# A change to a kernel

A Trainium2 kernel in Tile for eight cores. Each change is traced through the code before it is run; then its result is given, and at the end why.

## The kernel

This version passes the check below.

~~~python
import numpy as np
import ml_dtypes
import concourse.bass as bass
from concourse import mybir
F = mybir.dt.float32
B = mybir.dt.bfloat16
AF = mybir.ActivationFunctionType
OP = mybir.AluOpType
AX = mybir.AxisListType
NL, H, T, C = 6, 16, 128, 128
INNER, DI = 1024, 341
LN2 = 0.6931471805599453
ISC = float(1.0 / np.sqrt(128 / 16))
def input_shard_spec():
    ax = ("core_a", "core_b", "hbm")
    return {"x": (ax, None, None), "ctx_1024": (ax, None, None)}
def _tables():
    f = np.arange(32, dtype=np.float64)
    inv_freq = 1.0 / 10000.0 ** (2 * f / 64)
    t = np.arange(T, dtype=np.float64)
    ang = inv_freq[:, None] * t[None, :]
    base = (2 * f + 0.4 * 64) / (1.4 * 64)
    sc = base[:, None] ** ((t[None, :] - 64) / 16.0)
    cos, sin = np.cos(ang), np.sin(ang)
    cq, sq, ck, sk = 8 * cos * sc, 8 * sin * sc, cos / sc, sin / sc
    tab = np.stack([cq, ck, sq, sk], 1)
    tab = np.tile(tab, (4, 1, 1)).astype(np.float32)
    i = np.arange(T)
    ok = (i[None, :] >= i[:, None]) & (i[None, :] <= i[:, None] + 32)
    mask = np.where(ok, 0.0, -1e30).astype(np.float32)
    ident = np.eye(128, dtype=np.float32)
    cent = (np.eye(128) - 1.0 / 128).astype(np.float32)
    ones = np.full((128, 128), 1.0 / 128, np.float32)
    sel = np.zeros((128, 4), np.float32)
    sel[np.arange(128), np.arange(128) // 32] = 1
    cb = np.concatenate([ident, cent, ones, sel, mask], 1).astype(ml_dtypes.bfloat16)
    return tab, cb, ident
HOP = {"pe": 0.20, "dve": 0.14, "act": 0.15, "pool": 0.14}
TBL = 1.28
def pe(cols, n=1):
    return cols / 2050.0 + 0.003 * n
def vps(n):
    return 0.065 + 0.00104 * n
def vbf(n):
    return 0.065 + 0.00052 * n
def ac(n):
    return 0.06 + 0.000833 * n
def po_(n):
    return 0.11 + 0.00208 * n
TB = {"LDG": -0.66, "R": 0.5, "S": -1.3, "T": -0.3, "X": -1.36, "XA": -1.1, "XF": -3.22, "av": 1.97, "ex": -0.86, "exF": 4.55, "exa": -1.63, "exb": -3.37, "fin": -0.14, "fl": 0.7, "ge": -1.24, "h": 2.14, "hb": -4.11, "hh": 4.97, "kr": -2.66, "ln": 3.87, "lnF": 2.72, "lna": -0.0, "lnb": -3.16, "lnc": 0.91, "ltab": 0.5, "mine": 6.0, "mk": 3.16, "mx": -3.46, "o": 3.57, "oT": -1.28, "pT": -5.4, "pc": 5.27, "pf": 5.84, "pln": 2.09, "pm": 5.22, "pn": -6.83, "pox": -1.05, "pqs": -4.42, "proj": -3.56, "pt": -1.85, "ptp": 2.13, "pv": -1.06, "pvF": 1.39, "qk": -3.39, "qks": -2.41, "qv": -3.8, "qvT": -0.92, "qvb": -0.02, "rc": 3.98, "sqF": -0.2, "ss": -1.45, "st": -0.25, "sx": 1.31, "tT": -2.41, "tg": 2.76, "tge": 0.62, "tr": 2.6, "v": -4.97, "va": -0.14, "wo": 2.53, "wqvT": -1.67, "wqvTc": 6.01, "x1T": -4.73, "x1b": 2.44, "xgF": 9.55, "xn": -3.05, "xnF": 5.28, "xsA": 2.04, "xsAb": -3.52, "xsAt": -2.1, "xsFb": 3.94, "xsFt": 2.22, "y": 0.03, "y2b": -3.55, "yx": -5.57}
PEN = {"XA.act": 0.71, "XA.dve": 0.98, "XF.act": 0.01, "XF.dve": 0.22, "kr.dve": 0.12, "kr.pool": -0.32, "mine.act": 0.77, "mine.dve": 0.29, "p.dve": -0.78, "p.pool": -0.46, "qk.act": -0.48, "qk.dve": -0.92, "qvT.act": -0.79, "qvT.dve": 0.44, "sq.act": 1.02, "sq.dve": 0.57, "sq.pool": 0.41, "va.act": -0.42, "va.dve": -0.21, "xgF.dve": 1.04, "xgF.pool": 0.91, "xsAb.act": -0.85, "xsAb.dve": -0.35, "xsAt.act": -0.83, "xsAt.dve": 0.92, "xsFb.act": -0.93, "xsFb.dve": 0.1, "xsFt.act": -0.71, "xsFt.dve": 0.34}
class Op:
    __slots__ = ("eng", "fn", "deps", "table", "alloc", "bias", "idx", "bl", "succ", "start", "end", "on", "uses", "name", "rel", "key", "pen")
class Sched:
    def __init__(self, banks=7):
        self.ops, self.lastw, self.readers = [], {}, {}
        self.banks = banks
        self.tiles = {}
        self.avail = {}
    def op(self, name, eng, reads, writes, fn, table=None, alloc=None, bias=0.0):
        o = Op()
        o.name, o.eng, o.fn, o.table, o.alloc, o.bias = name, eng, fn, table, alloc, bias
        o.deps, o.succ, o.idx = {}, [], len(self.ops)
        o.key = name.rstrip("0123456789")
        o.bias += TB.get(o.key, 0.0)
        o.pen = {e: PEN.get(o.key + "." + e, 0.0) for e in eng}
        o.rel = max([self.avail.get(r, 0.0) for r in reads], default=0.0)
        for r in reads:
            if r in self.lastw:
                o.deps[self.lastw[r].idx] = 1
            self.readers.setdefault(r, []).append(o)
        for w in writes:
            for q in self.readers.get(w, []):
                if q is not o:
                    o.deps[q.idx] = 1
            if w in self.lastw:
                o.deps[self.lastw[w].idx] = 1
            self.lastw[w] = o
            self.readers[w] = []
        o.uses = [r for r in list(reads) + list(writes) if r in self.tiles or r == alloc]
        if alloc is not None:
            self.tiles[alloc] = [0, None]
            o.uses = list(dict.fromkeys(o.uses + [alloc]))
        o.uses = list(dict.fromkeys(o.uses))
        for t in o.uses:
            self.tiles[t][0] += 1
        o.deps = list(o.deps)
        self.ops.append(o)
        return o
    def run(self):
        ops = self.ops
        for o in ops:
            for d in o.deps:
                ops[d].succ.append(o)
        for o in reversed(ops):
            c = min(o.eng.values())
            o.bl = c + max([s.bl + 0.15 for s in o.succ], default=0.0)
        indeg = [len(o.deps) for o in ops]
        ready = [o for o in ops if not indeg[o.idx]]
        free = {"pe": 0.0, "dve": 0.0, "act": 0.0, "pool": 0.0}
        bank_free = {i: 0.0 for i in range(self.banks)}
        left = {t: v[0] for t, v in self.tiles.items()}
        where, lastuse, last = {}, {}, {}
        tstate, pending = "e", 0
        order = []
        n = len(ops)
        done = 0
        self.busy = {k: 0.0 for k in free}
        while done < n:
            best = None
            cand = []
            for o in ready:
                if o.alloc is not None and not bank_free:
                    continue
                for e, c in o.eng.items():
                    if e == "act":
                        if o.table == "e" and tstate == "g":
                            continue
                        if o.table == "g" and tstate != "g":
                            continue
                    est = max(free[e], o.rel)
                    for t in o.uses:
                        u = last.get(t)
                        if u is not None and u[1] != e and u[0] + HOP[u[1]] > est:
                            est = u[0] + HOP[u[1]]
                    for d in o.deps:
                        q = ops[d]
                        t = q.end + (0.0 if (q.on == e == "pe") else HOP[q.on])
                        if t > est:
                            est = t
                    if o.alloc is not None:
                        t = min(bank_free.values())
                        if t > est:
                            est = t
                    cand.append((est, e, c, o))
            if not cand:
                raise RuntimeError("schedule stuck")
            per = {}
            for x in cand:
                k = x[3].idx
                if k not in per or x[0] + x[2] + x[3].pen[x[1]] < per[k][0] + per[k][2] + x[3].pen[per[k][1]]:
                    per[k] = x
            tmin = min(x[0] for x in per.values())
            pick = max((x for x in per.values() if x[0] <= tmin + 0.02), key=lambda x: (x[3].bl + x[3].bias, -x[3].idx))
            est, e, c, o = pick
            if o.table == "LDG":
                pending += 1
                c = TBL if tstate != "g" else 0.0
                o.uses = o.uses
                o.name = "LDG" if c else "NOP"
                tstate = "g"
            o.start, o.end, o.on = est, est + c, e
            free[e] = o.end
            self.busy[e] += c
            if o.alloc is not None:
                b = min(bank_free, key=lambda i: bank_free[i])
                del bank_free[b]
                where[o.alloc] = b
                self.tiles[o.alloc][1] = b
                lastuse[o.alloc] = 0.0
            for t in o.uses:
                left[t] -= 1
                last[t] = (o.end, e)
                lastuse[t] = max(lastuse[t], o.end + HOP[e])
                if left[t] == 0:
                    bank_free[where[t]] = lastuse[t]
            order.append(o)
            if o.table == "g":
                pending -= 1
                if pending == 0:
                    order.append("LDE")
                    free["act"] += TBL
                    self.busy["act"] += TBL
                    tstate = "e"
            ready.remove(o)
            for s in o.succ:
                indeg[s.idx] -= 1
                if not indeg[s.idx]:
                    ready.append(s)
            done += 1
        self.order = order
        return max(o.end for o in ops)
GRP = 2
MKG = 2
BIAS1 = -9.28
AVAIL = {"x_tok": 2.7, "ctx": 3.0, "wqv": 3.3, "brow": 4.0, "gg": 5.0, "qsr": 7.0, "tab": 8.0, "wqkv0": 9.0, "maskt": 12, "lnr": 13, "b1r": 14, "w10": 15, "wo0": 13, "w20": 17}
for _l in range(1, NL):
    for _k, _n in enumerate(("wqkv", "wo", "w1", "w2")):
        AVAIL[f"{_n}{_l}"] = 17 + 7 * (_l - 1) + 3 + _k
def program(S, E):
    def x_attn(b):
        n = f"{b}"
        o = S.op
        o("st6" + n, {"dve": 0.27}, ["x_tok"], ["mv" + n], lambda e: E.bn(b))
        o("lna" + n, {"act": 0.19}, ["mv" + n], ["lta" + n], lambda e: E.ln_a(b), table="e")
        o("exa" + n, {"act": 0.10}, ["lta" + n], ["rs" + n], lambda e: E.ex_a(b), table="e")
        o("xn0" + n, {"dve": 0.22}, ["rs" + n, "mv" + n, "x_tok"], ["xn0" + n], lambda e: E.xn0(b))
        p = "p_t" + n
        o("tr" + n, {"pe": pe(384, 3)}, ["xn0" + n, "x_tok", "ctx"], [p], lambda e: E.tr0(b), alloc=p)
        o("tT" + n, {"dve": 0.27}, [p], ["tT" + n], lambda e: E.tT(b))
        p2 = "p_q" + n
        o("qvb" + n, {"pe": pe(512, 4)}, ["brow", "mv" + n], [p2], lambda e: E.qvb(b), alloc=p2)
        o("qv" + n, {"pe": pe(384, 3)}, ["tT" + n, "wqvT"], [p2], lambda e: E.qv(b))
        o("qvT" + n, {"dve": 0.47, "act": 0.4}, [p2], ["qvT" + n], lambda e: E.qvT(b, e))
        p3 = "p_s" + n
        o("sx" + n, {"pe": pe(128)}, ["qvT" + n], [p3], lambda e: E.sx(b), alloc=p3)
        o("mx" + n, {"dve": 0.40}, [p3], ["nms" + n], lambda e: E.mx(b))
        o("ex" + n, {"act": 0.34}, [p3, "nms" + n], ["pe" + n], lambda e: E.exx(b), table="e")
        o("pn" + n, {"dve": 0.35}, ["pe" + n], ["pn" + n], lambda e: E.pn(b))
        p4 = "p_p" + n
        o("ptp" + n, {"pe": pe(128)}, ["pn" + n], [p4], lambda e: E.ptp(b), alloc=p4)
        o("pT" + n, {"dve": 0.13}, [p4], ["pT" + n], lambda e: E.pT(b))
        p5 = "p_o" + n
        o("pox" + n, {"pe": pe(128)}, ["pT" + n, "qvT" + n], [p5], lambda e: E.pox(b), alloc=p5)
        o("x1b" + n, {"dve": 0.26}, [p5, "tg", "tT" + n], ["x1b" + n], lambda e: E.x1b(b))
        o("x1T" + n, {"dve": 0.26}, [p5, "tg", "tT" + n], ["x1T" + n], lambda e: E.x1T(b))
        p6 = "p_m" + n
        o("pm" + n, {"pe": pe(128)}, ["x1b" + n], [p6], lambda e: E.pm(b), alloc=p6)
        o("sq0" + n, {"act": 0.17}, [p6], ["sq0" + n], lambda e: E.sq0(b))
        o("pv0" + n, {"pe": pe(128)}, ["sq0" + n], [p6], lambda e: E.pv0(b))
        o("lnb" + n, {"act": 0.25}, [p6], ["ltb" + n], lambda e: E.ln_b(b), table="e")
        o("exb" + n, {"act": 0.20}, ["ltb" + n], ["rstd0" + n], lambda e: E.ex_b(b), table="e")
        o("xsA0" + n, {"dve": 0.40}, ["rstd0" + n, p6], ["xsAt" + n, "xsAb" + n], lambda e: E.xs0(b))
        o("X0" + n, {"dve": 0.20}, ["rstd0" + n, p6], ["X" + n], lambda e: E.X0(b))
    def front(b, l):
        n = f"{b}"
        o = S.op
        bi = BIAS1 if b else 0.0
        pu = f"_{l}_{n}"
        for g in range(4):
            G = f"{g}{n}"
            p = f"pqk{g}" + pu
            o("proj" + G, {"pe": pe(512, 16)}, ["xsAt" + n, "xsAb" + n, f"wqkv{l}"], [p], lambda e, g=g, p=p: E.proj(b, l, g, p), alloc=p, bias=bi)
            o("qk" + G, {"act": ac(512), "dve": vps(512)}, [p], ["qk" + G], lambda e, g=g, p=p: E.qk(b, g, p, e), bias=bi)
            o("sq" + G, {"dve": vbf(512), "pool": po_(512), "act": 0.53}, ["qk" + G], ["sq" + G], lambda e, g=g: E.sq(b, g, e), bias=bi)
        ng = E.grp
        for g0 in range(0, 4, ng):
            G = f"{g0}{n}"
            p2 = f"ss{g0}" + pu
            for g in range(g0, g0 + ng):
                o(f"ss{g}{n}", {"pe": pe(70)}, [f"sq{g}{n}"], [p2], lambda e, g=g, p=p2: E.ss(b, g, p), alloc=p2 if g == g0 else None, bias=bi)
            o("fl" + G, {"dve": 0.08}, [p2], ["fl" + G], lambda e, g=g0, p=p2: E.fl(b, g, p), bias=bi)
            o("ln" + G, {"act": 0.11}, ["fl" + G], ["lt" + G], lambda e, g=g0: E.ln_c(b, g), table="e", bias=bi)
            o("ex" + G, {"act": 0.20}, ["lt" + G], ["rr" + G], lambda e, g=g0: E.ex_c(b, g), table="e", bias=bi)
        for hf in range(2):
            p = f"pv{hf}" + pu
            o(f"v{hf}" + n, {"pe": pe(512)}, ["xsAt" + n, "xsAb" + n, f"wqkv{l}"], [p], lambda e, h=hf, p=p: E.vproj(b, l, h, p), alloc=p, bias=bi)
            o(f"va{hf}" + n, {"act": ac(512), "dve": vps(512)}, [p], [f"va{l % 2}{hf}" + n], lambda e, h=hf, p=p: E.va(b, l, h, p, e), bias=bi)
        for g in range(4):
            G = f"{g}{n}"
            p = f"R{g}" + pu
            o("R" + G, {"pe": pe(256, 8)}, [f"rr{g - g % E.grp}{n}"], [p], lambda e, g=g, p=p: E.R(b, g, p), alloc=p, bias=bi)
            o("t0" + G, {"dve": vbf(512)}, [p, "qk" + G], [f"t0{G}"], lambda e, g=g, p=p: E.t0(b, g, p), bias=bi)
            for k in range(2):
                o(f"p12{k}" + G, {"dve": vbf(512), "pool": po_(512)}, [f"t0{G}", f"ltab{l}"], [f"p12{k}" + G], lambda e, g=g, k=k: E.p12(b, l, g, k, e), bias=bi)
            for s in range(2):
                o(f"kr{s}" + G, {"pool": po_(128), "dve": 0.2}, ["p121" + G], [f"kr{s}" + G], lambda e, g=g, s=s: E.kr(b, g, s, e), bias=bi)
    def back(b, l):
        n = f"{b}"
        o = S.op
        bi = BIAS1 if b else 0.0
        pu = f"_{l}_{n}"
        for r in range(4):
            p = f"st{r}" + pu
            o(f"mk{r}" + n, {"pe": pe(512)}, [f"t0{MKG}{n}", "maskt"], [p], lambda e, r=r, p=p: E.mask(p), alloc=p, bias=bi)
        sts = [f"st{r}" + pu for r in range(4)]
        for g in range(4):
            o(f"S{g}" + n, {"pe": pe(512, 16)}, [f"{t}{g}{n}" for t in ("p120", "kr0", "kr1")], sts, lambda e, g=g: E.scores(b, g, sts), bias=bi)
        for r in range(4):
            G = f"{r}{n}"
            p = f"st{r}" + pu
            o("pt" + G, {"act": ac(512)}, [p], ["pt" + G], lambda e, r=r, p=p: E.expo(b, r, p), table="e", bias=bi)
            p2 = f"po{r}" + pu
            o("av" + G, {"pe": pe(260, 4)}, ["pt" + G, f"va{l % 2}{r // 2}{n}"], [p2], lambda e, r=r, p=p2: E.av(b, l, r, p), alloc=p2, bias=bi)
            o("rc" + G, {"dve": 0.09}, [p2], ["rc" + G], lambda e, r=r, p=p2: E.rc(b, l, r, p), bias=bi)
            o("o" + G, {"dve": vps(256)}, [p2, "rc" + G], ["o" + G], lambda e, r=r, p=p2: E.o(b, l, r, p), bias=bi)
            p3 = f"pot{r}" + pu
            o("T" + G, {"pe": pe(256, 2)}, ["o" + G], [p3], lambda e, r=r, p=p3: E.trans(b, r, p), alloc=p3, bias=bi)
            o("oT" + G, {"dve": 0.20, "act": ac(256)}, [p3], ["oT" + G], lambda e, r=r, p=p3: E.oT(b, r, p, e), bias=bi)
        py = "py" + pu
        o("yx" + n, {"pe": pe(512)}, ["oT0" + n, "X" + n], [py], lambda e: E.yx(b, py), alloc=py, bias=bi)
        for r in range(4):
            o(f"wo{r}" + n, {"pe": pe(256, 2)}, [f"oT{r}" + n, f"wo{l}"], [py], lambda e, r=r: E.wo(b, l, r, py), bias=bi)
        cp = {"act": 0.17, "dve": 0.2}
        o("xsFt" + n, cp, [py], ["xsFt" + n], lambda e: E.xst(b, py, 0, e), bias=bi)
        o("xsFb" + n, cp, [py], ["xsFb" + n], lambda e: E.xsb(b, py, 0, e), bias=bi)
        o("XF" + n, cp, [py], ["X" + n], lambda e: E.xres(b, py, e), bias=bi - 3)
        pc = "pc" + pu
        o("pc" + n, {"pe": pe(128)}, ["xsFt" + n, "xsFb" + n], [pc], lambda e: E.pc(b, pc), alloc=pc, bias=bi)
        o("sqF" + n, {"act": 0.16}, [pc], ["sqF" + n], lambda e: E.sqF(b, pc), bias=bi)
        o("pvF" + n, {"pe": pe(128)}, ["sqF" + n], [pc], lambda e: E.pvF(b, pc), bias=bi)
        o("lnF" + n, {"act": 0.25}, [pc], ["ltF" + n], lambda e: E.lnF(b, pc), table="e", bias=bi)
        o("exF" + n, {"act": 0.20}, ["ltF" + n], ["rsF" + n], lambda e: E.exF(b), table="e", bias=bi)
        o("LDG", {"act": TBL}, ["rsF" + n], ["gtab" + n], None, table="LDG", bias=bi)
        o("xnF" + n, {"dve": 0.20}, [pc, "rsF" + n], ["xn2" + n], lambda e: E.xnF(b, pc), bias=bi)
        o("xgF" + n, {"dve": 0.10, "pool": 0.25}, ["xn2" + n, "lnconst"], ["xnF" + n], lambda e: E.xgF(b, l, e), bias=bi)
        ph = [f"ph{k}" + pu for k in range(2)]
        for k in (1, 0):
            o(f"hb{k}" + n, {"pe": pe(384, 3)}, ["b1r", "xsFt" + n], [ph[k]], lambda e, k=k: E.hbias(l, k, ph[k]), alloc=ph[k], bias=bi)
            o(f"h{k}" + n, {"pe": pe(384, 3)}, ["xnF" + n, f"w1{l}"], [ph[k]], lambda e, k=k: E.h(b, l, k, ph[k]), bias=bi)
        o("ge" + n, {"act": 0.37}, [ph[1], "gtab" + n], ["ge" + n], lambda e: E.ge(b, ph[1]), table="g", bias=bi + 5)
        o("hh" + n, {"dve": 0.47}, [ph[0], "ge" + n], ["hh" + n], lambda e: E.hh(b, ph[0]), bias=bi)
        p2 = "py2" + pu
        o("y2b" + n, {"pe": pe(640)}, ["xnF" + n, "X" + n, "lnconst"], [p2], lambda e: E.y2b(b, l, p2), alloc=p2, bias=bi)
        o("y2" + n, {"pe": pe(384, 3)}, ["hh" + n, f"w2{l}"], [p2], lambda e: E.y2(b, l, p2), bias=bi)
        if l < NL - 1:
            o("xsAt" + n, cp, [p2], ["xsAt" + n], lambda e: E.xst(b, p2, 1, e), bias=bi)
            o("xsAb" + n, cp, [p2], ["xsAb" + n], lambda e: E.xsb(b, p2, 1, e), bias=bi)
            o("XA" + n, cp, [p2], ["X" + n], lambda e: E.xres(b, p2, e), bias=bi - 3)
        else:
            o("fin" + n, {"dve": 0.27}, [p2, "x1T" + n, "tg"], ["fin" + n], lambda e: E.fin(b, p2))
    def final(b):
        n = f"{b}"
        p = "pf" + n
        S.op("pf" + n, {"pe": pe(512)}, ["fin" + n], [p], lambda e: E.pf(b, p), alloc=p)
        S.op("mine" + n, {"act": 0.2, "dve": 0.2}, [p], ["mine" + n], lambda e: E.mine(b, p, e))
    o = S.op
    S.avail.update(AVAIL)
    o("wqvT", {"pe": pe(256, 2)}, ["wqv"], ["p_w"], lambda e: E.pw(), alloc="p_w")
    o("wqvTc", {"dve": 0.2}, ["p_w"], ["wqvT"], lambda e: E.wqvTc())
    o("tge", {"act": 0.1}, ["gg"], ["tge"], lambda e: E.tge(), table="e")
    o("tg", {"dve": 0.4}, ["tge"], ["tg"], lambda e: E.tg())
    o("pqs", {"pe": pe(64)}, ["qsr"], ["p_qs"], lambda e: E.pqs(), alloc="p_qs")
    o("qks", {"dve": 0.1}, ["p_qs"], ["qks"], lambda e: E.qks())
    o("pln", {"pe": pe(64)}, ["lnr"], ["p_ln"], lambda e: E.pln(), alloc="p_ln")
    o("lnc", {"dve": 0.17}, ["p_ln"], ["lnconst"], lambda e: E.lnc())
    x_attn(0)
    x_attn(1)
    for l in range(NL):
        for k in range(4):
            o(f"ltab{l}", {"pool": 0.57}, ["qks", "tab"], [f"ltab{l}"] if k == 3 else [f"ltab{l}{k}"], lambda e, l=l, k=k: E.ltab(l, k))
            S.lastw[f"ltab{l}"] = S.ops[-1]
    for l in range(NL):
        for b in range(2):
            front(b, l)
        for b in range(2):
            back(b, l)
    for b in range(2):
        final(b)
def kernel(tc, ins, outs):
    nc = tc.nc
    out = outs[0]
    tab_np, cb_np, id_np = _tables()
    tab_d = nc.inline_tensor(tab_np.reshape(128, 512), name="ropetab")
    cb_d = nc.inline_tensor(cb_np, name="constb")
    idf_d = nc.inline_tensor(id_np, name="identf")
    from contextlib import ExitStack
    es = ExitStack()
    with es:
        P = es.enter_context(tc.sbuf_pool(name="pers", bufs=1))
        PS = es.enter_context(tc.psum_pool(name="ps", bufs=1))
        dma = nc.sync.dma_start
        x_tok = P.tile([128, 2, 128], B, name="x_tok")
        ctx_tok = P.tile([128, 2, 128], B, name="ctx_tok")
        cb = P.tile([128, 388], B, name="cb")
        idf = P.tile([128, 128], F, name="idf")
        tab = P.tile([128, 2, 2, 128], F, name="tab")
        wqv = P.tile([128, 2, 128], B, name="wqv")
        gg = P.tile([128, 2], B, name="gg")
        brow = P.tile([1, 3, 128], B, name="brow")
        qsr = P.tile([12, 2, 4, 32], B, name="qsr")
        lnr = P.tile([12, 128], B, name="lnr")
        b1r = P.tile([1, NL, 2, 384], B, name="b1r")
        b2r = P.tile([1, NL, 128], B, name="b2r")
        maskt = P.tile([128, 128], B, name="maskt")
        wqkv = [P.tile([128, 3072], B, name=f"wqkv{l}") for l in range(NL)]
        wo = [P.tile([128, 8, 128], B, name=f"wo{l}") for l in range(NL)]
        w1 = [P.tile([128, 2, 384], B, name=f"w1{l}") for l in range(NL)]
        w2 = [P.tile([128, 3, 128], B, name=f"w2{l}") for l in range(NL)]
        dma(out=x_tok[:], in_=ins["x"][:, :, :].rearrange("b t c -> t b c"))
        nc.scalar.dma_start(out=cb[:], in_=cb_d[:, 0:388])
        dma(out=ctx_tok[:], in_=ins["ctx_1024"][:, :, :].rearrange("b t c -> t b c"))
        nc.scalar.dma_start(out=wqv[:, 0, :], in_=ins["L0_xattn_Wq"][:, :])
        dma(out=wqv[:, 1, :], in_=ins["L0_xattn_Wv"][:, :])
        for k, n in enumerate(["L0_xattn_bq", "L0_xattn_qk_b", "L0_xattn_bv"]):
            nc.gpsimd.dma_start(out=brow[:, k, :], in_=ins[n][:].unsqueeze(0))
        for k, n in enumerate(["g_xattn", "g_ffn"]):
            nc.gpsimd.dma_start(out=gg[:, k : k + 1], in_=ins[n][:].unsqueeze(0).broadcast_to((128, 1)))
        for k, n in enumerate(["L0_ffn_q_scale", "L0_ffn_k_scale"]):
            for r in range(4):
                (nc.scalar.dma_start if r % 2 else dma)(out=qsr[6 * k : 6 * k + 6, :, r, :], in_=ins[n][:, :].rearrange("l (s f) -> l s f", s=2))
        dma(out=tab[:].rearrange("p a b c -> p (a b c)"), in_=tab_d[:, :])
        nc.gpsimd.memset(b1r[:, :, :, DI:384], 0.0)
        for l in range(NL):
            dma(out=wqkv[l][:], in_=ins["L0_ffn_Wqkv"][l, :, :])
            if l == 0:
                dma(out=maskt[:], in_=cb_d[:, 388:516])
                dma(out=lnr[0:6, :], in_=ins["L0_ffn_ln_g"][:, :])
                dma(out=lnr[6:12, :], in_=ins["L0_ffn_ln_b"][:, :])
                for k in range(2):
                    dma(out=b1r[:, :, k, 0:DI], in_=ins["L0_ffn_b1"][:, k * DI : (k + 1) * DI].unsqueeze(0))
                dma(out=b2r[:], in_=ins["L0_ffn_b2"][:, :].unsqueeze(0))
            dma(out=wo[l][:], in_=ins["L0_ffn_Wo"][l, :, :].rearrange("(k p) c -> p k c", p=128))
            nc.gpsimd.memset(w1[l][:, :, DI:384], 0.0)
            dma(out=w1[l][:, :, 0:DI], in_=ins["L0_ffn_W1"][l, :, :].rearrange("c (k d) -> c k d", k=2))
            dma(out=w2[l][:, 0:2, :], in_=ins["L0_ffn_W2"][l, 0:256, :].rearrange("(k p) c -> p k c", p=128))
            dma(out=w2[l][0 : DI - 256, 2, :], in_=ins["L0_ffn_W2"][l, 256:DI, :])
            if l == 0:
                dma(out=idf[:], in_=idf_d[:, :])
        idb = cb[:, 0:128]
        cent = cb[:, 128:256]
        onesb = cb[:, 256:384]
        sel = cb[:, 384:388]
        maskb = maskt[:]
        onerow = P.tile([1, 128], B, name="onerow")
        nc.vector.memset(onerow[:], 1.0)
        epsc = P.tile([128, 2], F, name="epsc")
        nc.vector.memset(epsc[:, 0:1], 1e-5)
        nc.vector.memset(epsc[:, 1:2], 9 * LN2)
        tge_t = P.tile([128, 2], F, name="tge")
        tg_t = P.tile([128, 2], F, name="tg")
        wqvT_t = P.tile([128, 2, 128], B, name="wqvT")
        qks_t = P.tile([128, 2, 2, 12], B, name="qks")
        lngb = P.tile([128, 12], F, name="lngb")
        ltab_t = [P.tile([128, 2, 4, 128], B, name=f"ltab{l}") for l in range(NL)]
        def pt2(shape, dt, name):
            return [P.tile(shape, dt, name=f"{name}{b}") for b in range(2)]
        def pt24(shape, dt, name):
            return [[P.tile(shape, dt, name=f"{name}{b}{g}") for g in range(4)] for b in range(2)]
        x1T_t = pt2([128, 128], F, "x1T")
        X_t = pt2([128, 128], F, "X")
        xsA = pt2([128, 128], B, "xsA")
        xsF = pt2([128, 128], B, "xsF")
        vaug = [[P.tile([128, 16, 66], B, name=f"va{b}{i}") for i in range(2)] for b in range(2)]
        for b in range(2):
            nc.gpsimd.memset(xsA[b][:], 0.0)
            nc.gpsimd.memset(xsF[b][:], 0.0)
            for i in range(2):
                nc.gpsimd.memset(vaug[b][i][:, :, 64:65], 1.0)
        mine_t = P.tile([128, 2, 128], B, name="mine")
        stats = P.tile([128, NL, 2, 4, 4], F, name="stats")
        st6 = pt2([128, 6], F, "st6")
        mv = pt2([128, 2], F, "mv")
        sc1 = pt2([128, 8], F, "sc1")
        xn0_t = pt2([128, 128], B, "xn0")
        tT_t = pt2([128, 3, 128], B, "tT")
        qvT_t = pt2([128, 3, 128], B, "qvT")
        pe_t = pt2([128, 128], B, "pe")
        pn_t = pt2([128, 128], B, "pn")
        pT_t = pt2([128, 128], B, "pT")
        x1b_t = pt2([128, 128], B, "x1b")
        sqa = pt2([128, 128], B, "sqa")
        ltF_t = pt2([128, 128], F, "ltF")
        rsF_t = pt2([128, 128], F, "rsF")
        xn2_t = pt2([128, 128], B, "xn2")
        xnF_t = pt2([128, 128], B, "xnF")
        ge_t = pt2([128, 3, 128], B, "ge")
        hh_t = pt2([128, 3, 128], B, "hh")
        oTa = pt2([128, 8, 128], B, "oTa")
        qk_t = pt24([128, 2, 2, 128], B, "qk")
        sq_t = pt24([128, 2, 2, 128], B, "sq")
        fl_t = pt2([128, 4, 8], F, "fl")
        lt_t = pt2([128, 4, 8], F, "lt")
        rr_t = pt2([128, 4, 8], B, "rr")
        t0_t = pt24([128, 4, 128], B, "t0")
        p12_t = pt24([128, 2, 4, 128], B, "p12")
        kr_t = pt24([128, 2, 128], B, "kr")
        pts_t = pt24([128, 4, 128], B, "pts")
        o_t = pt24([128, 4, 64], B, "o")
        mm = nc.tensor.matmul
        tt = nc.vector.tensor_tensor
        act = nc.scalar.activation
        V = nc.vector
        ENG = {"dve": nc.vector, "pool": nc.gpsimd}
        def copy(e, dst, src):
            if e == "act":
                return nc.scalar.copy(dst, src)
            return ENG[e].tensor_copy(dst, src)
        live = {}
        bank_of = {}
        def al(name, shape, dt=F):
            t = PS.tile(shape, dt, name=name, tag=f"bank{bank_of[name]}")
            live[name] = t
            return t
        class E:
            pairs = False
            nb = 2
            grp = GRP
            def pw(self):
                t = al("p_w", [128, 2, 128], B)
                for k in range(2):
                    nc.tensor.transpose(t[:, k, :], wqv[:, k, :], idb)
            def wqvTc(self):
                V.tensor_copy(wqvT_t[:], live["p_w"][:])
            def tge(self):
                act(tge_t[:], gg[:], AF.Exp, scale=2.0)
            def tg(self):
                V.tensor_scalar(tge_t[:], tge_t[:], 1.0, None, OP.add)
                V.reciprocal(tge_t[:], tge_t[:])
                V.tensor_scalar(tg_t[:], tge_t[:], -2.0, 1.0, OP.mult, OP.add)
            def pqs(self):
                t = al("p_qs", [128, 2, 12])
                for s in range(2):
                    mm(t[:, s, :], qsr[:, s, :, :].rearrange("p r f -> p (r f)"), idb[0:12, 0:12], start=True, stop=True)
            def qks(self):
                V.tensor_copy(qks_t[:, 0], live["p_qs"][:])
                V.tensor_copy(qks_t[:, 1, 0], live["p_qs"][:, 0])
                V.tensor_scalar(qks_t[:, 1, 1], live["p_qs"][:, 1], -1.0, None, OP.mult)
            def pln(self):
                nc.tensor.transpose(al("p_ln", [128, 12], B)[:], lnr[:], idb[0:12, 0:12])
            def lnc(self):
                V.tensor_copy(lngb[:], live["p_ln"][:])
            def ltab(self, l, i):
                s, k = i // 2, i % 2
                nc.gpsimd.tensor_tensor(
                    ltab_t[l][:, s, 2 * k : 2 * k + 2, :],
                    tab[:, s, k, :].unsqueeze(1).broadcast_to((128, 2, 128)),
                    qks_t[:, s, :, 6 * k + l : 6 * k + l + 1].broadcast_to((128, 2, 128)),
                    OP.mult,
                )
            def bn(self, b):
                V.bn_stats(st6[b][:], x_tok[:, b, :])
                V.bn_aggr(mv[b][:], st6[b][:])
            def ln_a(self, b):
                act(sc1[b][:, 0:1], mv[b][:, 1:2], AF.Ln, bias=epsc[:, 0:1])
            def ex_a(self, b):
                act(sc1[b][:, 1:2], sc1[b][:, 0:1], AF.Exp, scale=-0.5)
            def xn0(self, b):
                V.tensor_scalar(xn0_t[b][:], x_tok[:, b, :], mv[b][:, 0:1], sc1[b][:, 1:2], OP.subtract, OP.mult)
            def tr0(self, b):
                t = al(f"p_t{b}", [128, 3, 128], B)
                nc.tensor.transpose(t[:, 1, :], ctx_tok[:, b, :], idb)
                nc.tensor.transpose(t[:, 0, :], x_tok[:, b, :], idb)
                nc.tensor.transpose(t[:, 2, :], xn0_t[b][:], idb)
            def tT(self, b):
                V.tensor_copy(tT_t[b][:], live[f"p_t{b}"][:])
            def qvb(self, b):
                t = al(f"p_q{b}", [128, 3, 128])
                mm(t[:, 0, :], brow[:, 0, :], onerow[:], start=True, stop=False)
                mm(t[:, 0, :], brow[:, 1, :], onerow[:], start=False, stop=False)
                mm(t[:, 1, :], brow[:, 2, :], onerow[:], start=False, stop=False)
                mm(t[:, 2, :], onerow[:], brow[:, 2, :], start=False, stop=False)
            def qv(self, b):
                t, tT = live[f"p_q{b}"], tT_t[b]
                mm(t[:, 0, :], wqvT_t[:, 0, :], tT[:, 2, :], start=False, stop=False)
                mm(t[:, 1, :], wqvT_t[:, 1, :], tT[:, 1, :], start=False, stop=False)
                mm(t[:, 2, :], tT[:, 1, :], wqvT_t[:, 1, :], start=False, stop=True)
            def qvT(self, b, e):
                copy(e, qvT_t[b][:], live[f"p_q{b}"][:])
            def sx(self, b):
                mm(al(f"p_s{b}", [128, 128])[:], qvT_t[b][:, 0, :], qvT_t[b][:, 1, :], start=True, stop=True)
            def mx(self, b):
                V.reduce_max(sc1[b][:, 2:3], live[f"p_s{b}"][:], axis=AX.X)
                V.tensor_scalar(sc1[b][:, 3:4], sc1[b][:, 2:3], -ISC, None, OP.mult)
            def exx(self, b):
                act(pe_t[b][:], live[f"p_s{b}"][:], AF.Exp, scale=ISC, bias=sc1[b][:, 3:4], accum_out=sc1[b][:, 4:5])
            def pn(self, b):
                V.reciprocal(sc1[b][:, 5:6], sc1[b][:, 4:5])
                V.tensor_scalar(pn_t[b][:], pe_t[b][:], sc1[b][:, 5:6], None, OP.mult)
            def ptp(self, b):
                nc.tensor.transpose(al(f"p_p{b}", [128, 128], B)[:], pn_t[b][:], idb)
            def pT(self, b):
                V.tensor_copy(pT_t[b][:], live[f"p_p{b}"][:])
            def pox(self, b):
                mm(al(f"p_o{b}", [128, 128])[:], qvT_t[b][:, 2, :], pT_t[b][:], start=True, stop=True)
            def x1b(self, b):
                V.scalar_tensor_tensor(x1b_t[b][:], live[f"p_o{b}"][:], tg_t[:, 0:1], tT_t[b][:, 0, :], OP.mult, OP.add)
            def x1T(self, b):
                V.scalar_tensor_tensor(x1T_t[b][:], live[f"p_o{b}"][:], tg_t[:, 0:1], tT_t[b][:, 0, :], OP.mult, OP.add)
            def pm(self, b):
                mm(al(f"p_m{b}", [128, 2, 128])[:, 0, :], cent, x1b_t[b][:], start=True, stop=True)
            def sq0(self, b):
                act(sqa[b][:], live[f"p_m{b}"][:, 0, :], AF.Square)
            def pv0(self, b):
                mm(live[f"p_m{b}"][:, 1, :], onesb, sqa[b][:], start=True, stop=True)
            def ln_b(self, b):
                act(ltF_t[b][:], live[f"p_m{b}"][:, 1, :], AF.Ln, bias=epsc[:, 0:1])
            def ex_b(self, b):
                act(rsF_t[b][:], ltF_t[b][:], AF.Exp, scale=-0.5)
            def xs0(self, b):
                d, r = live[f"p_m{b}"][:, 0, :], rsF_t[b]
                tt(xsA[b][0:64, :], d[0:64, :], r[0:64, :], OP.mult)
                tt(xsA[b][64:128, 1:128], d[64:128, 0:127], r[64:128, 0:127], OP.mult)
            def X0(self, b):
                tt(X_t[b][:], live[f"p_m{b}"][:, 0, :], rsF_t[b][:], OP.mult)
            def proj(self, b, l, g, p):
                t = al(p, [128, 2, 2, 128])
                for k in range(2):
                    for s in range(2):
                        for r in range(4):
                            o = 1024 * k + 64 * (4 * r + g) + 32 * s
                            mm(t[32 * r : 32 * r + 32, k, s, :], wqkv[l][:, o : o + 32], xsA[b][:], start=True, stop=True)
            def qk(self, b, g, p, e):
                copy(e, qk_t[b][g][:], live[p][:])
            def sq(self, b, g, e):
                if e == "act":
                    act(sq_t[b][g][:], qk_t[b][g][:], AF.Square)
                else:
                    ENG[e].tensor_tensor(sq_t[b][g][:], qk_t[b][g][:], qk_t[b][g][:], OP.mult)
            def ss(self, b, g, p):
                t = al(p, [128, GRP, 8]) if g % GRP == 0 else live[p]
                for k in range(2):
                    for s in range(2):
                        mm(t[:, g % GRP, 4 * k : 4 * k + 4], sq_t[b][g][:, k, s, :], sel, start=(s == 0), stop=(s == 1))
            def fl(self, b, g, p):
                V.tensor_scalar(fl_t[b][:, g : g + GRP, :], live[p][:], 1e-24, None, OP.max)
            def ln_c(self, b, g):
                act(lt_t[b][:, g : g + GRP, :], fl_t[b][:, g : g + GRP, :], AF.Ln, scale=float(2**18))
            def ex_c(self, b, g):
                act(rr_t[b][:, g : g + GRP, :], lt_t[b][:, g : g + GRP, :], AF.Exp, scale=-0.5, bias=epsc[:, 1:2])
            def vproj(self, b, l, h, p):
                t = al(p, [128, 8, 64])
                mm(t[:].rearrange("p a b -> p (a b)"), xsA[b][:], wqkv[l][:, 2048 + 512 * h : 2560 + 512 * h], start=True, stop=True)
            def va(self, b, l, h, p, e):
                copy(e, vaug[b][l % 2][:, 8 * h : 8 * h + 8, 0:64], live[p][:])
            def R(self, b, g, p):
                t, rr = al(p, [128, 2, 128], B), rr_t[b][:, g, :]
                for k in range(2):
                    for r in range(4):
                        nc.tensor.transpose(t[32 * r : 32 * r + 32, k, :], rr[:, 4 * k + r : 4 * k + r + 1].broadcast_to((128, 32)), idb)
            def t0(self, b, g, p):
                tt(t0_t[b][g][:].rearrange("p (k s) t -> p k s t", k=2), qk_t[b][g][:], live[p][:].unsqueeze(2).broadcast_to((128, 2, 2, 128)), OP.mult)
            def p12(self, b, l, g, k, e):
                ks = slice(2 * k, 2 * k + 2)
                ENG[e].tensor_tensor(p12_t[b][g][:, :, ks, :], t0_t[b][g][:, ks, :].unsqueeze(1).broadcast_to((128, 2, 2, 128)), ltab_t[l][:, :, ks, :], OP.mult)
            def kr(self, b, g, s, e):
                p = p12_t[b][g]
                ENG[e].tensor_tensor(kr_t[b][g][:, s, :], p[:, 0, 2 + s, :], p[:, 1, 3 - s, :], OP.add)
            def mask(self, p):
                t = al(p, [128, 4, 128])
                mm(t[:], idb, maskb.unsqueeze(1).broadcast_to((128, 4, 128)), start=True, stop=False)
            def scores(self, b, g, ps):
                q, kr = p12_t[b][g], kr_t[b][g]
                for i, (s, src) in enumerate(((0, q[:, 0, 0, :]), (1, q[:, 0, 1, :]), (0, q[:, 1, 1, :]), (1, q[:, 1, 0, :]))):
                    for r, p in enumerate(ps):
                        sl = slice(32 * r, 32 * r + 32)
                        mm(live[p][:, g, :], kr[sl, s, :], src[sl, :], start=False, stop=(i == 3 and g == 3))
            def expo(self, b, r, p):
                act(pts_t[b][r][:], live[p][:], AF.Exp)
            def av(self, b, l, r, p):
                t = al(p, [128, 4, 66])
                for g in range(4):
                    mm(t[:, g, 0:65], pts_t[b][r][:, g, :], vaug[b][l % 2][:, 4 * r + g, 0:65], start=True, stop=True)
            def rc(self, b, l, r, p):
                V.reciprocal(stats[:, l, b, r, :], live[p][:, :, 64])
            def o(self, b, l, r, p):
                tt(o_t[b][r][:], live[p][:, :, 0:64], stats[:, l, b, r, :].unsqueeze(2).broadcast_to((128, 4, 64)), OP.mult)
            def trans(self, b, r, p):
                t = al(p, [128, 2, 128], B)
                for c in range(2):
                    nc.tensor.transpose(t[:, c, :], o_t[b][r][:, 2 * c : 2 * c + 2, :].rearrange("p a b -> p (a b)"), idb)
            def oT(self, b, r, p, e):
                copy(e, oTa[b][:, 2 * r : 2 * r + 2, :], live[p][:])
            def yx(self, b, p):
                mm(al(p, [128, 128])[:], idf[:], X_t[b][:], start=True, stop=False)
            def wo(self, b, l, r, p):
                for c in range(2):
                    mm(live[p][:], wo[l][:, 2 * r + c, :], oTa[b][:, 2 * r + c, :], start=False, stop=(r == 3 and c == 1))
            def xst(self, b, p, w, e):
                copy(e, (xsF[b], xsA[b])[w][0:64, :], live[p][0:64, :])
            def xsb(self, b, p, w, e):
                copy(e, (xsF[b], xsA[b])[w][64:128, 1:128], live[p][64:128, 0:127])
            def xres(self, b, p, e):
                copy(e, X_t[b][:], live[p][:])
            def pc(self, b, p):
                mm(al(p, [128, 2, 128])[:, 0, :], cent, xsF[b][:], start=True, stop=True)
            def sqF(self, b, p):
                act(sqa[b][:], live[p][:, 0, :], AF.Square)
            def pvF(self, b, p):
                mm(live[p][:, 1, :], onesb, sqa[b][:], start=True, stop=True)
            def lnF(self, b, p):
                act(ltF_t[b][:], live[p][:, 1, :], AF.Ln, bias=epsc[:, 0:1])
            def exF(self, b):
                act(rsF_t[b][:], ltF_t[b][:], AF.Exp, scale=-0.5)
            def xnF(self, b, p):
                tt(xn2_t[b][:], live[p][:, 0, :], rsF_t[b][:], OP.mult)
            def xgF(self, b, l, e):
                ENG[e].tensor_scalar(xnF_t[b][:], xn2_t[b][:], lngb[:, l : l + 1], lngb[:, 6 + l : 7 + l], OP.mult, OP.add)
            def hbias(self, l, k, p):
                t = al(p, [128, 3, 128])
                for c in range(3):
                    cs = slice(128 * c, 128 * c + 128)
                    mm(t[:, c, :], b1r[:, l, k, cs], onerow[:], start=(c == 0), stop=False)
            def h(self, b, l, k, p):
                for c in range(3):
                    cs = slice(128 * c, 128 * c + 128)
                    mm(live[p][:, c, :], w1[l][:, k, cs], xnF_t[b][:], start=False, stop=(c == 2))
            def ge(self, b, p):
                act(ge_t[b][:], live[p][:], AF.Gelu)
            def hh(self, b, p):
                tt(hh_t[b][:], live[p][:], ge_t[b][:], OP.mult)
            def y2b(self, b, l, p):
                t = al(p, [128, 128])
                mm(t[:], idf[:], X_t[b][:], start=True, stop=False)
                mm(t[:], b2r[:, l, :], onerow[:], start=False, stop=False)
            def y2(self, b, l, p):
                for c in range(3):
                    kk = 128 if c < 2 else DI - 256
                    mm(live[p][:], w2[l][0:kk, c, :], hh_t[b][0:kk, c, :], start=False, stop=(c == 2))
            def fin(self, b, p):
                V.scalar_tensor_tensor(ltF_t[b][:], live[p][:], tg_t[:, 1:2], x1T_t[b][:], OP.mult, OP.add)
            def pf(self, b, p):
                nc.tensor.transpose(al(p, [128, 128])[:], ltF_t[b][:], idf[:])
            def mine(self, b, p, e):
                copy(e, mine_t[:, b, :], live[p][:])
        em = E()
        S = Sched()
        program(S, em)
        S.run()
        for k, v in S.tiles.items():
            bank_of[k] = v[1]
        with tc.manual_schedule(engines={mybir.EngineType.PE, mybir.EngineType.Activation, mybir.EngineType.DVE, mybir.EngineType.Pool}):
            nc.scalar.preload_act_table_set("natural_log_exp_and_others")
            warm = PS.tile([128, 512], F, name="warm", tag="bank7")
            pe_t_end = 3.0
            for o in S.order:
                if o != "LDE" and o.on == "pe":
                    gap = o.start - pe_t_end
                    while gap > 0.18:
                        n = 256 if gap > 0.3 else 128
                        mm(warm[:, 0:n], idb, cb[:, 0:n], start=True, stop=True)
                        gap -= n / 2050.0 + 0.03
                    pe_t_end = o.end
                if o == "LDE":
                    nc.scalar.preload_act_table_set("natural_log_exp_and_others")
                elif o.name == "LDG":
                    nc.scalar.preload_act_table_set("gelu_and_others")
                elif o.name != "NOP":
                    o.fn(o.on)
        every = P.tile([128, 8, 2, 128], B, name="every")
        with tc.collective(replica_groups=[list(range(8))], shared_outs=[every[:]], sems=1) as cc:
            (recv,) = cc.sems
            cc.remote_dma_broadcast_einops(
                every[:].rearrange("p r b c -> p r (b c)"), mine_t[:].rearrange("p b c -> p (b c)"), remote_sem=recv, repeat="R p f -> S p R f"
            )
            cc.wait_inc(recv, 16, acquire=[every[:]])
        nc.sync.dma_start(out=out[:, :, :].rearrange("(r b) t c -> t r b c", b=2), in_=every[:])
~~~

## The check

Each version is built for the chip and then run in the instruction-level simulator with its race detector on. The run must end, and the outputs must be finite and agree with the reference within bounds. A version can fail by a data race, a semaphore race, a deadlock, NaN or inf, wrong values, a read of memory that it has not written, or a refusal by the build. The simulator fills memory that was never written with NaN and refuses most reads of bytes that still belong to an earlier tile. Tile gives a tile its slot at its first write; tiles of one tag take their slots in the order in which the code first writes them, while other ready work may be reordered; a deadlock over slots is found when the kernel is built.

## Change 1, to the kernel above

~~~diff
--- before.py
+++ after.py
@@ -35,10 +35,12 @@
     sel[np.arange(128), np.arange(128) // 32] = 1
     cb = np.concatenate([ident, cent, ones, sel, mask], 1).astype(ml_dtypes.bfloat16)
     return tab, cb, ident
-HOP = {"pe": 0.20, "dve": 0.14, "act": 0.15, "pool": 0.14}
+HOP = {"pe": {"pe": 0.0, "dve": 0.20, "act": 0.20, "pool": 0.20}, "dve": {"pe": 0.17, "dve": 0.13, "act": 0.15, "pool": 0.155}}
+HOP["act"] = {"pe": 0.18, "dve": 0.15, "act": 0.145, "pool": 0.155}
+HOP["pool"] = {"pe": 0.18, "dve": 0.15, "act": 0.15, "pool": 0.13}
 TBL = 1.28
 def pe(cols, n=1):
-    return cols / 2050.0 + 0.003 * n
+    return cols / 1945.0
 def vps(n):
     return 0.065 + 0.00104 * n
 def vbf(n):
@@ -46,9 +48,9 @@
 def ac(n):
     return 0.06 + 0.000833 * n
 def po_(n):
-    return 0.11 + 0.00208 * n
-TB = {"LDG": -0.66, "R": 0.5, "S": -1.3, "T": -0.3, "X": -1.36, "XA": -1.1, "XF": -3.22, "av": 1.97, "ex": -0.86, "exF": 4.55, "exa": -1.63, "exb": -3.37, "fin": -0.14, "fl": 0.7, "ge": -1.24, "h": 2.14, "hb": -4.11, "hh": 4.97, "kr": -2.66, "ln": 3.87, "lnF": 2.72, "lna": -0.0, "lnb": -3.16, "lnc": 0.91, "ltab": 0.5, "mine": 6.0, "mk": 3.16, "mx": -3.46, "o": 3.57, "oT": -1.28, "pT": -5.4, "pc": 5.27, "pf": 5.84, "pln": 2.09, "pm": 5.22, "pn": -6.83, "pox": -1.05, "pqs": -4.42, "proj": -3.56, "pt": -1.85, "ptp": 2.13, "pv": -1.06, "pvF": 1.39, "qk": -3.39, "qks": -2.41, "qv": -3.8, "qvT": -0.92, "qvb": -0.02, "rc": 3.98, "sqF": -0.2, "ss": -1.45, "st": -0.25, "sx": 1.31, "tT": -2.41, "tg": 2.76, "tge": 0.62, "tr": 2.6, "v": -4.97, "va": -0.14, "wo": 2.53, "wqvT": -1.67, "wqvTc": 6.01, "x1T": -4.73, "x1b": 2.44, "xgF": 9.55, "xn": -3.05, "xnF": 5.28, "xsA": 2.04, "xsAb": -3.52, "xsAt": -2.1, "xsFb": 3.94, "xsFt": 2.22, "y": 0.03, "y2b": -3.55, "yx": -5.57}
-PEN = {"XA.act": 0.71, "XA.dve": 0.98, "XF.act": 0.01, "XF.dve": 0.22, "kr.dve": 0.12, "kr.pool": -0.32, "mine.act": 0.77, "mine.dve": 0.29, "p.dve": -0.78, "p.pool": -0.46, "qk.act": -0.48, "qk.dve": -0.92, "qvT.act": -0.79, "qvT.dve": 0.44, "sq.act": 1.02, "sq.dve": 0.57, "sq.pool": 0.41, "va.act": -0.42, "va.dve": -0.21, "xgF.dve": 1.04, "xgF.pool": 0.91, "xsAb.act": -0.85, "xsAb.dve": -0.35, "xsAt.act": -0.83, "xsAt.dve": 0.92, "xsFb.act": -0.93, "xsFb.dve": 0.1, "xsFt.act": -0.71, "xsFt.dve": 0.34}
+    return 0.115 + 0.00195 * n
+TB = {"LDG": 0.88, "R": 4.16, "S": -1.17, "T": -2.02, "X": -2.53, "XA": 1.26, "XF": 0.55, "av": -0.5, "ex": -1.67, "exF": -3.45, "exa": -0.22, "exb": 3.76, "fin": 1.45, "fl": 4.63, "ge": 0.76, "h": 1.63, "hb": 0.18, "hh": 0.7, "kr": -6.86, "ln": 4.91, "lnF": -0.97, "lna": 5.95, "lnb": 2.29, "lnc": -0.74, "ltab": -0.11, "mine": -0.97, "mk": -0.88, "mx": -3.54, "o": 3.57, "oT": 3.25, "p": 0.36, "pT": 3.22, "pc": -1.11, "pf": -1.16, "pln": 2.81, "pm": 1.76, "pn": 1.22, "pox": 1.78, "pqs": 1.44, "proj": -2.22, "pt": -2.25, "ptp": -4.55, "pv": 2.84, "pvF": -1.67, "qk": -0.91, "qks": 0.05, "qv": -1.19, "qvT": -5.95, "qvb": -1.52, "rc": 3.98, "sq": -0.15, "sqF": -4.02, "ss": -2.01, "st": 3.77, "sx": -4.9, "t": 1.77, "tT": -5.03, "tg": -5.44, "tge": 5.78, "tr": 4.17, "v": -2.97, "va": 0.39, "wo": -1.77, "wqvT": -0.25, "wqvTc": 3.13, "x1T": -4.77, "x1b": -2.25, "xgF": 4.03, "xn": 1.55, "xnF": 4.65, "xsA": -1.22, "xsAb": 0.21, "xsAt": 4.04, "xsFb": 2.64, "xsFt": -6.36, "y": -5.91, "y2b": 1.24, "yx": -3.27}
+PEN = {"XA.act": 0.85, "XA.dve": -0.25, "XF.act": -0.1, "XF.dve": -0.44, "kr.dve": 0.42, "kr.pool": 0.05, "mine.act": 0.88, "mine.dve": -0.02, "oT.act": -0.36, "oT.dve": -0.8, "p.dve": 0.35, "p.pool": 0.62, "qk.act": -0.77, "qk.dve": -0.76, "qvT.act": 0.88, "qvT.dve": -0.09, "sq.act": 1.16, "sq.dve": 0.52, "sq.pool": 0.35, "va.act": -0.26, "va.dve": -0.31, "xgF.dve": 0.65, "xgF.pool": -0.27, "xsAb.act": -0.26, "xsAb.dve": -0.46, "xsAt.act": 0.29, "xsAt.dve": 0.03, "xsFb.act": -0.92, "xsFb.dve": 1.01, "xsFt.act": 0.18, "xsFt.dve": 0.06}
 class Op:
     __slots__ = ("eng", "fn", "deps", "table", "alloc", "bias", "idx", "bl", "succ", "start", "end", "on", "uses", "name", "rel", "key", "pen")
 class Sched:
@@ -121,11 +123,11 @@
                     est = max(free[e], o.rel)
                     for t in o.uses:
                         u = last.get(t)
-                        if u is not None and u[1] != e and u[0] + HOP[u[1]] > est:
-                            est = u[0] + HOP[u[1]]
+                        if u is not None and u[1] != e and u[0] + HOP[u[1]][e] > est:
+                            est = u[0] + HOP[u[1]][e]
                     for d in o.deps:
                         q = ops[d]
-                        t = q.end + (0.0 if (q.on == e == "pe") else HOP[q.on])
+                        t = q.end + HOP[q.on][e]
                         if t > est:
                             est = t
                     if o.alloc is not None:
@@ -149,6 +151,8 @@
                 o.uses = o.uses
                 o.name = "LDG" if c else "NOP"
                 tstate = "g"
+            if e == "pe" and est > free[e] + 0.03:
+                c += 0.1
             o.start, o.end, o.on = est, est + c, e
             free[e] = o.end
             self.busy[e] += c
@@ -161,7 +165,7 @@
             for t in o.uses:
                 left[t] -= 1
                 last[t] = (o.end, e)
-                lastuse[t] = max(lastuse[t], o.end + HOP[e])
+                lastuse[t] = max(lastuse[t], o.end + HOP[e]["pe"])
                 if left[t] == 0:
                     bank_free[where[t]] = lastuse[t]
             order.append(o)
@@ -182,7 +186,7 @@
         return max(o.end for o in ops)
 GRP = 2
 MKG = 2
-BIAS1 = -9.28
+BIAS1 = -7.56
 AVAIL = {"x_tok": 2.7, "ctx": 3.0, "wqv": 3.3, "brow": 4.0, "gg": 5.0, "qsr": 7.0, "tab": 8.0, "wqkv0": 9.0, "maskt": 12, "lnr": 13, "b1r": 14, "w10": 15, "wo0": 13, "w20": 17}
 for _l in range(1, NL):
     for _k, _n in enumerate(("wqkv", "wo", "w1", "w2")):
@@ -238,7 +242,7 @@
             G = f"{g0}{n}"
             p2 = f"ss{g0}" + pu
             for g in range(g0, g0 + ng):
-                o(f"ss{g}{n}", {"pe": pe(70)}, [f"sq{g}{n}"], [p2], lambda e, g=g, p=p2: E.ss(b, g, p), alloc=p2 if g == g0 else None, bias=bi)
+                o(f"ss{g}{n}", {"pe": 0.085}, [f"sq{g}{n}"], [p2], lambda e, g=g, p=p2: E.ss(b, g, p), alloc=p2 if g == g0 else None, bias=bi)
             o("fl" + G, {"dve": 0.08}, [p2], ["fl" + G], lambda e, g=g0, p=p2: E.fl(b, g, p), bias=bi)
             o("ln" + G, {"act": 0.11}, ["fl" + G], ["lt" + G], lambda e, g=g0: E.ln_c(b, g), table="e", bias=bi)
             o("ex" + G, {"act": 0.20}, ["lt" + G], ["rr" + G], lambda e, g=g0: E.ex_c(b, g), table="e", bias=bi)
@@ -252,9 +256,9 @@
             o("R" + G, {"pe": pe(256, 8)}, [f"rr{g - g % E.grp}{n}"], [p], lambda e, g=g, p=p: E.R(b, g, p), alloc=p, bias=bi)
             o("t0" + G, {"dve": vbf(512)}, [p, "qk" + G], [f"t0{G}"], lambda e, g=g, p=p: E.t0(b, g, p), bias=bi)
             for k in range(2):
-                o(f"p12{k}" + G, {"dve": vbf(512), "pool": po_(512)}, [f"t0{G}", f"ltab{l}"], [f"p12{k}" + G], lambda e, g=g, k=k: E.p12(b, l, g, k, e), bias=bi)
+                o(f"p12{k}" + G, {"dve": vbf(512), "pool": po_(512)}, [f"t0{G}", f"ltab{l}_{k}", f"ltab{l}_{2 + k}"], [f"p12{k}" + G], lambda e, g=g, k=k: E.p12(b, l, g, k, e), bias=bi)
             for s in range(2):
-                o(f"kr{s}" + G, {"pool": po_(128), "dve": 0.2}, ["p121" + G], [f"kr{s}" + G], lambda e, g=g, s=s: E.kr(b, g, s, e), bias=bi)
+                o(f"kr{s}" + G, {"pool": po_(128), "dve": 0.135}, ["p121" + G], [f"kr{s}" + G], lambda e, g=g, s=s: E.kr(b, g, s, e), bias=bi)
     def back(b, l):
         n = f"{b}"
         o = S.op
@@ -278,7 +282,7 @@
             o("T" + G, {"pe": pe(256, 2)}, ["o" + G], [p3], lambda e, r=r, p=p3: E.trans(b, r, p), alloc=p3, bias=bi)
             o("oT" + G, {"dve": 0.20, "act": ac(256)}, [p3], ["oT" + G], lambda e, r=r, p=p3: E.oT(b, r, p, e), bias=bi)
         py = "py" + pu
-        o("yx" + n, {"pe": pe(512)}, ["oT0" + n, "X" + n], [py], lambda e: E.yx(b, py), alloc=py, bias=bi)
+        o("yx" + n, {"pe": 0.135}, ["oT0" + n, "X" + n], [py], lambda e: E.yx(b, py), alloc=py, bias=bi)
         for r in range(4):
             o(f"wo{r}" + n, {"pe": pe(256, 2)}, [f"oT{r}" + n, f"wo{l}"], [py], lambda e, r=r: E.wo(b, l, r, py), bias=bi)
         cp = {"act": 0.17, "dve": 0.2}
@@ -293,7 +297,7 @@
         o("exF" + n, {"act": 0.20}, ["ltF" + n], ["rsF" + n], lambda e: E.exF(b), table="e", bias=bi)
         o("LDG", {"act": TBL}, ["rsF" + n], ["gtab" + n], None, table="LDG", bias=bi)
         o("xnF" + n, {"dve": 0.20}, [pc, "rsF" + n], ["xn2" + n], lambda e: E.xnF(b, pc), bias=bi)
-        o("xgF" + n, {"dve": 0.10, "pool": 0.25}, ["xn2" + n, "lnconst"], ["xnF" + n], lambda e: E.xgF(b, l, e), bias=bi)
+        o("xgF" + n, {"dve": 0.223, "pool": 0.4}, ["xn2" + n, "lnconst"], ["xnF" + n], lambda e: E.xgF(b, l, e), bias=bi)
         ph = [f"ph{k}" + pu for k in range(2)]
         for k in (1, 0):
             o(f"hb{k}" + n, {"pe": pe(384, 3)}, ["b1r", "xsFt" + n], [ph[k]], lambda e, k=k: E.hbias(l, k, ph[k]), alloc=ph[k], bias=bi)
@@ -301,7 +305,7 @@
         o("ge" + n, {"act": 0.37}, [ph[1], "gtab" + n], ["ge" + n], lambda e: E.ge(b, ph[1]), table="g", bias=bi + 5)
         o("hh" + n, {"dve": 0.47}, [ph[0], "ge" + n], ["hh" + n], lambda e: E.hh(b, ph[0]), bias=bi)
         p2 = "py2" + pu
-        o("y2b" + n, {"pe": pe(640)}, ["xnF" + n, "X" + n, "lnconst"], [p2], lambda e: E.y2b(b, l, p2), alloc=p2, bias=bi)
+        o("y2b" + n, {"pe": 0.2}, ["xnF" + n, "X" + n, "lnconst"], [p2], lambda e: E.y2b(b, l, p2), alloc=p2, bias=bi)
         o("y2" + n, {"pe": pe(384, 3)}, ["hh" + n, f"w2{l}"], [p2], lambda e: E.y2(b, l, p2), bias=bi)
         if l < NL - 1:
             o("xsAt" + n, cp, [p2], ["xsAt" + n], lambda e: E.xst(b, p2, 1, e), bias=bi)
@@ -328,8 +332,7 @@
     x_attn(1)
     for l in range(NL):
         for k in range(4):
-            o(f"ltab{l}", {"pool": 0.57}, ["qks", "tab"], [f"ltab{l}"] if k == 3 else [f"ltab{l}{k}"], lambda e, l=l, k=k: E.ltab(l, k))
-            S.lastw[f"ltab{l}"] = S.ops[-1]
+            o(f"ltab{l}", {"pool": 0.57}, ["qks", "tab"], [f"ltab{l}_{k}"], lambda e, l=l, k=k: E.ltab(l, k))
     for l in range(NL):
         for b in range(2):
             front(b, l)
@@ -709,7 +712,7 @@
                     while gap > 0.18:
                         n = 256 if gap > 0.3 else 128
                         mm(warm[:, 0:n], idb, cb[:, 0:n], start=True, stop=True)
-                        gap -= n / 2050.0 + 0.03
+                        gap -= n / 1945.0 + 0.02
                     pe_t_end = o.end
                 if o == "LDE":
                     nc.scalar.preload_act_table_set("natural_log_exp_and_others")
~~~

### Trace

1. The hunks, in order.
 - `HOP` becomes a nested table, producer then consumer. `pe()` loses its `0.003 * n` term, and `po_`, `TB` and `PEN` get new numbers.
 - In `run`, three `HOP` reads take a second index, and `if e == "pe" and est > free[e] + 0.03: c += 0.1` is new.
 - `BIAS1` goes from -9.28 to -7.56. Costs change for `ss`, `kr`, `yx`, `xgF` and `y2b`.
 - `p12` reads `ltab{l}_{k}` and `ltab{l}_{2 + k}` in place of `ltab{l}`. The `ltab` ops write `ltab{l}_{k}`, and the hand-set `S.lastw` line goes.
 - The warm-up gap step becomes `n / 1945.0 + 0.02`.
 - No tile, shape, semaphore, pool tag or instruction body is edited. What can move is emission order, the engine picked for an op with two or three options, the bank given to each PSUM tile, the number of table loads, and the number of warm matmuls.

2. Does every `HOP` lookup resolve? The keys are `pe` and `dve` from the first literal, then `act` and `pool` by assignment. Each inner dict carries all four names. The reads are `HOP[u[1]][e]`, `HOP[q.on][e]` and `HOP[e]["pe"]`, whose indices come from `eng` dicts holding only those names. No arithmetic on a bare `HOP[x]` is left. The old special case, zero from PE to PE, is now `HOP["pe"]["pe"]` = 0.0.

3. Are the tables complete? `TB.get(o.key, 0.0)` and `PEN.get(..., 0.0)` both default. New keys such as `"p"`, `"t"` and `"sq"` match names stripped of digits (`p120..`, `t0..`, `sq..`). They change only `bias` and `pen`, never `deps`.

4. The `ltab` names carry real dependencies, so they need a hand run. The op with index i writes `ltab_t[l][:, s, 2 * k : 2 * k + 2, :]` with `s, k = i // 2, i % 2`.
 - i=0: s=0, columns 0:2. i=1: s=0, columns 2:4.
 - i=2: s=1, columns 0:2. i=3: s=1, columns 2:4.
 
 `p12` reads `ltab_t[l][:, :, ks, :]` with `ks = slice(2 * k, 2 * k + 2)`. For k=0 that is both s and columns 0:2, written by i=0 and i=2, named `ltab{l}_0` and `ltab{l}_2`. For k=1 it is columns 2:4, written by i=1 and i=3, named `_1` and `_3`. The read list `_{k}`, `_{2 + k}` is exactly that.

5. Are those names registered before the readers? The loop over `NL` with `ltab` ops stands before the loop that calls `front`, so `self.lastw` holds all 24 names when `p12` looks them up. For l=0, l=3 and l=5 the strings agree. No other op writes a name with an underscore after `ltab`. Could a `p12` of k=0 now be emitted before `ltab` i=1? Yes, but it touches none of columns 2:4. A later pool write there is at most ordered behind it by Tile, and that edge points backwards in emission order, so it cannot form a cycle.

6. Does a changed emission order break a shared buffer whose names differ? Tile takes emission order as program order, so reuse must be ordered by names or chains.
 - `ltF_t` is written by `ln_b`, `lnF` and `fin`; `rsF_t` by `ex_b` and `exF`. `exF` at layer 0 follows `pc`, `xsFt`, `yx` and so `X0`, and it follows `proj` and so `xsA0`. Both readers of the first `rsF_t` are earlier.
 - `fin` follows `y2`, `hh`, `h`, `xnF` and `exF`, the last reader of `ltF_t`.
 - `sqa` is rewritten by `sqF`, long after `pv0` by the same chain.
 - `vaug` alternates by `l % 2` under names that do the same. `stats` has a slot per layer.
 - `fl_t`, `lt_t`, `rr_t`, `p12_t`, `kr_t`, `pts_t`, `o_t` and `oTa` carry one name per slice, and the readers lists give the write-after-read edge.
 - `xsF` halves are `xsFt` and `xsFb`; `pc` reads both. `hbias` lists `xsFt` without touching it, which only adds an edge.
 
 None of these depends on the numbers.

7. Name collisions: `sq0` of batch 0 and `sq{g}{n}` with g=0 are both `"sq00"`. The later write waits for the earlier and for its reader `pv0`. That is an extra edge and loses none, because `lastw` is replaced only after the new op depends on the old.

8. PSUM banks: can a tile get a bank still owed to another? `del bank_free[b]` at allocation, and the bank returns only when `left[t] == 0`, that is when every op listing the tile has been appended to `order`. With seven banks and a bufs=1 tag each, every first write of a successor comes in the code after all accesses of its predecessor. The wait for a slot therefore always points at earlier instructions, on any numbers, and under `manual_schedule` each engine follows that same order. A slot cycle needs a forward edge, and none exists.

9. Can the list scheduler itself stop with `schedule stuck`? Eight `mk` tiles of two batches exceed seven banks. `mk` needs `t0{MKG}`, g=2, and `S3` needs `R3`, which needs a bank. `R2` and `R3` become ready together from `rr2`, and `R` now carries 4.16 against -0.88 for `mk`; `R3` is ready before `t02` can end. The previous numbers were 0.5 and 3.16, so this margin grows. Once batch 0 has its four `st` banks and its `R3`, `S` and `pt` need no new bank and free four. Batch 1 is held back by 7.56 rather than 9.28, still well behind.

10. The table gate: in state `g`, ops with `table == "e"` wait. Batch 1 may then hold four `st` banks. Batch 0 needs at most `ph0`, `ph1` and `py2`, which makes seven, and the transient tiles (`po`, `pot`, `pqk`, `R`) drain on DVE, or on ACT copies that carry no table. `ge` takes `table="g"`, `pending` drops and `LDE` follows. The full event list cannot be formed by hand, so a small risk remains here.

11. Which engines may newly be chosen? `xgF` moves towards pool (0.4-0.27 against 0.223+0.65). It reads `xn2_t` and `lngb` and writes `xnF_t`, all SBUF. `sq`, `p12` and `kr` on pool also touch only SBUF. The options that read PSUM (`qk`, `va`, `oT`, `qvT`, `xsF*`, `xsAt`, `xsAb`, `XF`, `XA`, `mine`) list only ACT and DVE. The Trainium skill states that GpSimd cannot access PSUM, and no pool option breaks that.

12. Accumulation flags under a new order: `mk` starts each `st` bank and `S0`..`S3` add; `yx` starts and `wo` adds; `hb` starts at c=0, then `h` adds; `y2b` then `y2`. Each pair shares one tile name as a write, so write-after-write edges fix the order. In `ss` the second g reopens the bank with `start=(s == 0)`. The Trainium skill's PSUM page says this clears bits, not data, and the earlier groups are already complete. In `scores`, row tile r goes to bank `st{r}`, so two row tiles never share a bank.

13. The added 0.1 changes only `o.end`, the PE clock and `self.busy`, and what follows from them. The warm loop subtracts at least 128/1945+0.02, about 0.086, per trip, so it ends. Its matmuls write `bank7`, which the scheduler (banks 0 to 6) never hands out, and read `cb`, which is loaded by DMA.

14. Weighing: the only semantic edit is the `ltab` naming, and it is the riskiest access. It closes on `[f"t0{G}", f"ltab{l}_{k}", f"ltab{l}_{2 + k}"]` against `s, k = i // 2, i % 2`. The rest is cost numbers feeding an order that the dependency lists keep legal. The leftover doubts are a stuck scheduler for these exact numbers and a builder rule met only in a new order. The forecast is a pass.

Verdict before the run: it passes the check (chance of passing: 92 in 100).

### Result

The version passed the check.

## Why change 1 passed

A near version read memory that it had not written, or went out of bounds:

~~~text
concourse.bass_interp.WorkerFailure: Worker process crashed during simulation: 1 (exit code 1), 2 (exit code 1), 3 (exit code 1), 4 (exit code 1), 5 (exit code 1), 6 (exit code 1), 7 (exit code 1), 8 (exit code 1)
Worker 1 raised RuntimeError: Attempt to read data for sbuf tensor ltab0_210 (id: 50) accessed memory that's partially uninitialized
(The other workers' errors are in this exception's `raised`, and on stderr.)
~~~

From that version to this one (the hunks that bear on the fault; 2 others are left out):

~~~diff
--- before.py
+++ after.py
@@ -257,5 +257,5 @@
             o("t0" + G, {"dve": vbf(512)}, [p, "qk" + G], [f"t0{G}"], lambda e, g=g, p=p: E.t0(b, g, p), bias=bi)
             for k in range(2):
-                o(f"p12{k}" + G, {"dve": vbf(512), "pool": po_(512)}, [f"t0{G}", f"ltab{l}"], [f"p12{k}" + G], lambda e, g=g, k=k: E.p12(b, l, g, k, e), bias=bi)
+                o(f"p12{k}" + G, {"dve": vbf(512), "pool": po_(512)}, [f"t0{G}", f"ltab{l}_{k}", f"ltab{l}_{2 + k}"], [f"p12{k}" + G], lambda e, g=g, k=k: E.p12(b, l, g, k, e), bias=bi)
             for s in range(2):
                 o(f"kr{s}" + G, {"pool": po_(128), "dve": 0.135}, ["p121" + G], [f"kr{s}" + G], lambda e, g=g, s=s: E.kr(b, g, s, e), bias=bi)
@@ -333,6 +333,5 @@
     for l in range(NL):
         for k in range(4):
-            o(f"ltab{l}", {"pool": 0.57}, ["qks", "tab"], [f"ltab{l}"] if k == 3 else [f"ltab{l}{k}"], lambda e, l=l, k=k: E.ltab(l, k))
-            S.lastw[f"ltab{l}"] = S.ops[-1]
+            o(f"ltab{l}", {"pool": 0.57}, ["qks", "tab"], [f"ltab{l}_{k}"], lambda e, l=l, k=k: E.ltab(l, k))
     for l in range(NL):
         for b in range(2):
~~~

The easiest place to break is the order of the four `ltab` writes of a layer against `p12`. Emission order is program order for Tile, so a `p12` emitted before a write of its slice reads bytes nobody has written; Tile has no earlier write to wait for.

In the near version the first three ops write `ltab{l}{k}`, names that nothing reads. `S.lastw[f"ltab{l}"] = S.ops[-1]` ends on k=3, so of the four ops `p12`, reading `ltab{l}`, directly depends on that one alone. Op 3 writes `ltab{l}` while `S.lastw` holds op 2 there, so op 3 depends on op 2, and op 2 is covered through it; ops 0 and 1 are not. Yet `p12` for k=0 reads columns 0:2 for both s, written by ops 0 and 2, and for k=1 columns 2:4, written by ops 1 and 3. Ops 0 and 1 have no successors, so their `bl` is 0.57 and pool work with a longer tail may be picked before them. The message names `ltab0_210`, "partially uninitialized": layer 0's table with some slices written. It does not name the reader, but in the printed code only `p12` reads `ltab_t`, so it is a `p12` of layer 0.

The kernel before the change has the same naming; for ops 0 and 1 only the order that its cost numbers produced protected it.

Here each op writes `ltab{l}_{k}`, and `p12` reads `ltab{l}_{k}` and `ltab{l}_{2 + k}`, exactly its two writers, so no cost numbers can move it ahead. The rule comes from the scheduler code and the message.

On a chip. No chip run of this version is shown, and a pass in the simulator leaves that open.

The trace in hindsight. Steps 4 and 5 decided it: op i writes `s, k = i // 2, i % 2`, so k=0 needs ops 0 and 2, k=1 needs ops 1 and 3, and all 24 names are registered before `front`. The trace did not notice that the earlier kernel left two of the four orderings unenforced (on ops 0 and 1; op 2 was reached only through op 3), so it treated as a rename what also adds missing edges. Step 10 rested on an unrun event list and left a stuck scheduler open; step 14 also left a builder rule met in a new order. The pass settles both for these exact numbers only.

To carry over. When a hand-written scheduler is retuned, check that every reader's dependency names cover each op that writes a slice it reads. An order that passed under old cost numbers does not show that the dependency exists.
